# Deeper block ring for the expert FFN, slower-paced token scatter with a two-slot destination buffer, and earlier first block table

A Trainium2 kernel in raw Bass, reviewed for correctness before it was run.

## The reference

~~~python
import numpy as np
import jax
import jax.numpy as jnp
def _softmax(x, axis=-1):
    return jax.nn.softmax(x, axis=axis)
def _gelu(x):
    return jax.nn.gelu(x, approximate=True)
def _silu(x):
    return jax.nn.silu(x)
def _sigmoid(x):
    return jax.nn.sigmoid(x)
def _layernorm(x, axis=-1, eps=1e-05):
    m = jnp.mean(x, axis=axis, keepdims=True)
    v = jnp.var(x, axis=axis, keepdims=True)
    return (x - m) / jnp.sqrt(v + eps)
def _scatter_add(tgt, idx, src, axis=0):
    return tgt.at[idx].add(src)
def _segment_sum(src, seg, n):
    return jax.ops.segment_sum(src, seg, n)
kernel_name = 'mk_xattn_ffn_d1_seqx_r8_43a415'
def setup_inputs(seed: int=0):
    np.random.seed(seed)
    _w = jnp.asarray
    def _rec_inputs():
        import jax
        import jax.numpy as jnp
        _rk = jax.random.key(seed)
        x = -0.0002928 + 1 * jax.random.normal(jax.random.fold_in(_rk, 1), (128, 64, 128), jnp.float32)
        _lenS = 64 - jax.random.randint(jax.random.fold_in(_rk, 7), (128,), 0, max(1, 64 // 4) + 1, jnp.int32)
        _lenS2 = 64 - jax.random.randint(jax.random.fold_in(_rk, 8), (128,), 0, max(1, 64 // 4) + 1, jnp.int32)
        _ctx_1024P = jax.random.normal(jax.random.fold_in(_rk, 11), (128, 16, 128), jnp.float32)
        _ctx_1024c = jax.random.dirichlet(jax.random.fold_in(_rk, 511), 0.3 * jnp.ones((16,), jnp.float32), (128, 64))
        _ctx_1024t = jnp.einsum('bsk,bkd->bsd', _ctx_1024c, _ctx_1024P)
        _ctx_1024t = _ctx_1024t * jax.lax.rsqrt(jnp.mean(jnp.square(_ctx_1024t)) + 1e-12) * 0.953939
        ctx_1024 = -1.39393e-06 + 0.999914 * (_ctx_1024t + 0.3 * jax.random.normal(jax.random.fold_in(_rk, 611), (128, 64, 128), jnp.float32))
        return (x, ctx_1024)
    x, ctx_1024 = _rec_inputs()
    def _L0_xattn_setup():
        import jax, jax.numpy as jnp
        import numpy as np
        D_MODEL = 128
        NUM_HEADS = 16
        D_K = D_MODEL // NUM_HEADS
        def _split_heads(x, B, S):
            return x.reshape(B, S, NUM_HEADS, D_K).transpose(0, 2, 1, 3)
        key = jax.random.key(seed)
        ks = jax.random.split(key, 12)
        B, S, D = (2, 256, D_MODEL)
        s = 1.0 / np.sqrt(D)
        inp = {'Q': jax.random.normal(ks[0], (B, S, D), jnp.float32), 'K': jax.random.normal(ks[1], (B, S, D), jnp.float32), 'V': jax.random.normal(ks[2], (B, S, D), jnp.float32), 'Wq': jax.random.normal(ks[3], (D, D), jnp.float32) * s, 'bq': jax.random.normal(ks[4], (D,), jnp.float32) * s, 'Wk': jax.random.normal(ks[5], (D, D), jnp.float32) * s, 'bk': jax.random.normal(ks[6], (D,), jnp.float32) * s, 'Wv': jax.random.normal(ks[7], (D, D), jnp.float32) * s, 'bv': jax.random.normal(ks[8], (D,), jnp.float32) * s, 'Wo': jax.random.normal(ks[9], (D, D), jnp.float32) * s, 'bo': jax.random.normal(ks[10], (D,), jnp.float32) * s}
        return inp
    _L0_xattn_all = _L0_xattn_setup()
    _L0_xattn_in = {k: v for k, v in _L0_xattn_all.items() if k in ('Wq', 'bq', 'Wk', 'bk', 'Wv', 'bv', 'Wo', 'bo')}
    del _L0_xattn_all
    def _L0_ffn_setup():
        import jax, jax.numpy as jnp
        import numpy as np
        D_MODEL, D_FF, N_EXP = (128, 512, 8)
        key = jax.random.key(seed)
        ks = jax.random.split(key, 8)
        s = lambda fan_in: 1.0 / np.sqrt(fan_in)
        x = jax.random.normal(ks[0], (4, 256, D_MODEL), dtype=jnp.float32)
        Wr = jax.random.uniform(ks[1], (N_EXP, D_MODEL), jnp.float32, -s(D_MODEL), s(D_MODEL))
        br = jax.random.uniform(ks[2], (N_EXP,), jnp.float32, -s(D_MODEL), s(D_MODEL))
        W1 = jax.random.uniform(ks[3], (N_EXP, D_FF, D_MODEL), jnp.float32, -s(D_MODEL), s(D_MODEL))
        b1 = jax.random.uniform(ks[4], (N_EXP, D_FF), jnp.float32, -s(D_MODEL), s(D_MODEL))
        W2 = jax.random.uniform(ks[5], (N_EXP, D_MODEL, D_FF), jnp.float32, -s(D_FF), s(D_FF))
        b2 = jax.random.uniform(ks[6], (N_EXP, D_MODEL), jnp.float32, -s(D_FF), s(D_FF))
        return {'x': x, 'Wr': Wr, 'br': br, 'W1': W1, 'b1': b1, 'W2': W2, 'b2': b2}
    _L0_ffn_all = _L0_ffn_setup()
    _L0_ffn_in = {k: v for k, v in _L0_ffn_all.items() if k in ('Wr', 'br', 'W1', 'b1', 'W2', 'b2')}
    del _L0_ffn_all
    return {'x': x, 'ctx_1024': ctx_1024, 'L0_xattn_Wq': _L0_xattn_in['Wq'], 'L0_xattn_bq': _L0_xattn_in['bq'], 'L0_xattn_Wk': _L0_xattn_in['Wk'], 'L0_xattn_bk': _L0_xattn_in['bk'], 'L0_xattn_Wv': _L0_xattn_in['Wv'], 'L0_xattn_bv': _L0_xattn_in['bv'], 'L0_xattn_Wo': _L0_xattn_in['Wo'], 'L0_xattn_bo': _L0_xattn_in['bo'], 'L0_ffn_Wr': _L0_ffn_in['Wr'], 'L0_ffn_br': _L0_ffn_in['br'], 'L0_ffn_W1': _L0_ffn_in['W1'], 'L0_ffn_b1': _L0_ffn_in['b1'], 'L0_ffn_W2': _L0_ffn_in['W2'], 'L0_ffn_b2': _L0_ffn_in['b2']}
def reference(x, ctx_1024, L0_xattn_Wq, L0_xattn_bq, L0_xattn_Wk, L0_xattn_bk, L0_xattn_Wv, L0_xattn_bv, L0_xattn_Wo, L0_xattn_bo, L0_ffn_Wr, L0_ffn_br, L0_ffn_W1, L0_ffn_b1, L0_ffn_W2, L0_ffn_b2):
    import jax
    import jax.numpy as jnp
    def _L0_xattn_ref(Q, K, V, Wq, bq, Wk, bk, Wv, bv, Wo, bo):
        import jax, jax.numpy as jnp
        import numpy as np
        D_MODEL = 128
        NUM_HEADS = 16
        D_K = D_MODEL // NUM_HEADS
        def _split_heads(x, B, S):
            return x.reshape(B, S, NUM_HEADS, D_K).transpose(0, 2, 1, 3)
        B, S, D = Q.shape
        q = _split_heads(Q @ Wq.T + bq, B, S)
        k = _split_heads(K @ Wk.T + bk, B, S)
        v = _split_heads(V @ Wv.T + bv, B, S)
        scale = 1.0 / np.sqrt(D_K).astype(np.float32)
        scores = jnp.einsum('bhqd,bhkd->bhqk', q, k) * scale
        probs = jax.nn.softmax(scores, axis=-1)
        out = jnp.einsum('bhqk,bhkd->bhqd', probs, v)
        out = out.transpose(0, 2, 1, 3).reshape(B, S, D)
        return out @ Wo.T + bo
    def _L0_ffn_ref(x, Wr, br, W1, b1, W2, b2):
        import jax, jax.numpy as jnp
        import numpy as np
        D_MODEL, D_FF, N_EXP = (128, 512, 8)
        B, S, D = x.shape
        xf = x.reshape(-1, D)
        logits = xf @ Wr.T + br
        expert_idx = jnp.argmax(logits, axis=-1)
        h = jax.nn.relu(jnp.einsum('td,efd->etf', xf, W1) + b1[:, None, :])
        y = jnp.einsum('etf,edf->etd', h, W2) + b2[:, None, :]
        out = y[expert_idx, jnp.arange(xf.shape[0])]
        return out.reshape(B, S, D)
    x = x + _L0_xattn_ref(_layernorm(x, axis=-1), ctx_1024, ctx_1024, L0_xattn_Wq, L0_xattn_bq, L0_xattn_Wk, L0_xattn_bk, L0_xattn_Wv, L0_xattn_bv, L0_xattn_Wo, L0_xattn_bo)
    x = x + _L0_ffn_ref(_layernorm(x, axis=-1), L0_ffn_Wr, L0_ffn_br, L0_ffn_W1, L0_ffn_b1, L0_ffn_W2, L0_ffn_b2)
    return x
_drawn_inputs = setup_inputs
def setup_inputs(seed=0):
    import zlib
    import numpy as np
    out = dict(_drawn_inputs(seed))
    spreads = {}
    factors = {'L0_xattn_bk': 8.0, 'L0_ffn_b1': 3.258}
    for name, (base, spread) in spreads.items():
        noise = np.random.default_rng([zlib.crc32(name.encode()), seed]).standard_normal(out[name].shape)
        drawn = base * np.exp(spread * noise) if base else spread * noise
        out[name] = jnp.asarray(drawn.astype(out[name].dtype))
    for name, factor in factors.items():
        out[name] = (out[name] * factor).astype(out[name].dtype)
    return out
~~~

## The kernel before

This version passed the check below.

Parts that the change does not touch are left out, as marked.

~~~python
import concourse.bass as bass
from concourse import mybir
from contextlib import ExitStack
import numpy as np
P = 128
D = 128
SEQ = 64
BATCH = 128
TOK = BATCH * SEQ
NT = TOK // P
GT = 4
NG = NT // GT
GW = GT * P
H = 16
DK = D // H
HP = H // 2
E = 8
F = 512
FC = F // P
CAP = TOK + P
NB = TOK // P + E - 1
PADS = NB - TOK // P
ROWS = E * CAP + PADS * P
ST = 8
NS = NT // ST
RR = 8
ID, MU, RS = D, D + 1, D + 2
RW = D + 4
WEW = F + FC + D
EPS = 1e-5
SCALE = float(1.0 / np.sqrt(np.float32(DK)))
C_ID, C_TRI, C_ONE, C_OWN, C_DEN, C_SEL, C_PREF, C_BASE, C_LIM, C_BLK, C_EPS, C_1H, C_LE, C_END = np.cumsum(
    [0, P, P, P, 2 * DK, GT * 64, GT * P, E, E, NT, NB, 1, ST, E * E]).tolist()
(W_Q, W_K, W_V, W_BQ, W_BK, W_O, W_BV, W_BO, W_R, W_BR, W_END) = np.cumsum(
    [0, D, D, D, 1, 1, D, P, D, E, E]).tolist()
def constants():
    c = np.zeros((P, C_END), np.float32)
    p = np.arange(P)
    c[:, C_ID:C_ID + P] = np.eye(P)
    c[:, C_TRI:C_TRI + P] = p[:, None] < p[None, :]
    c[:, C_ONE:C_ONE + P] = 1
    for r in range(2):
        half = slice(SEQ * r, SEQ * r + SEQ)
        c[half, C_OWN + DK * r:C_OWN + DK * (r + 1)] = 1
        for t in range(GT):
            for z in range(2):
                c[half, C_DEN + 64 * t + 32 * z + 16 * z + DK * r + t:C_DEN + 64 * t + 32 * z + 16 * z + DK * (r + 1):GT] = 1
# ... lines 48 to 51 left out
    c[:, C_LIM:C_LIM + NT] = P * np.arange(NT)
    c[:, C_BLK:C_BLK + NB] = np.arange(NB)
    c[:, C_EPS] = EPS
    c[:, C_1H:C_1H + ST] = 1.5
# ... lines 56 to 60 left out
L_RD = 7
L_MUL = 8
L_X1 = 9
M_BN = L_X1 + 1
M_MOM = M_BN + ST - 1
M_SEED = 18
M_INV = (19, 20)
M_TR = L_X1 + 2
M_LG = M_TR + 1
M_TOP = 21
M_HOT = 22
M_RANK = 22
M_POS = 23
M_OUT = 23
INV_STEPS = 12
RK = 2 * P + 2 * ST * E
JS = 6
SOON = 2
STEPS = NT - ST + M_OUT - SOON + ST // 2
LAST = NT - ST + M_POS - SOON
F0 = NT + 3
J1 = 4
NB1 = (ST * (J1 + 1) * P - E * (P - 1)) // P
class Step:
    def __init__(self, it, r, ring):
        self.it, self.r, self.ring = it, r, ring
        self.n = it * ring + r
    def back(self, k):
        q, r = divmod(self.r - k, self.ring)
        return Step(self.it + q if q else self.it, r, self.ring)
    def turn(self, k):
        return self.it * (self.ring // k) + self.r // k + 1
    def batch(self, m):
# ... lines 94 to 96 left out
        return None if isinstance(j, int) and not 0 <= j < NS else j
    def routing(self, m):
        j = self.batch(m)
        if j is not None and j < JS:
# ... lines 101 to 103 left out
def need(eng, sem, value):
    if not isinstance(value, int) or value > 0:
        eng.wait_ge(sem, value)
def steps(eng, first, last, ring, body, peel=0, tail=0):
    lo = -(-max(first, peel) // ring)
    hi = (last - tail) // ring
    for n in range(first, lo * ring):
        body(Step(n // ring, n % ring, ring))
    if hi - lo > 1:
        with eng.Fori(lo, hi) as it:
# ... lines 114 to 117 left out
    for n in range(hi * ring, last):
        body(Step(n // ring, n % ring, ring))
def each_step(body):
    for n in range(STEPS):
        body(Step(n // ST, n % ST, ST))
def build(nc, x, ctxT, wts, we, w2, con, pad, ids, out):
    f32, i32 = mybir.dt.float32, mybir.dt.int32
    ALU, ACT, AX = mybir.AluOpType, mybir.ActivationFunctionType, mybir.AxisListType
    x_v = x.rearrange("(t p) d -> p t d", p=P)
    rows = nc.dram_tensor("rows", (ROWS, RW), f32).ap()
    ctx = ExitStack()
    with ctx:
        def sb(name, *shape, dt=f32):
            return ctx.enter_context(nc.sbuf_tensor(name, list(shape), dt))
        def sem(name):
            return ctx.enter_context(nc.semaphore(name))
        def sems(name, n):
            return [sem(f"{name}{i}") for i in range(n)]
        X = sb("X", P, NT, RW)
        BIG = sb("BIG", P, 3 * TOK)
        QT = BIG[:, 0:TOK]
        KT = BIG[:, TOK:2 * TOK]
        V = BIG[:, 2 * TOK:3 * TOK]
        C = sb("C", P, C_END)
        ident = C[:, C_ID:C_ID + P]
        W = sb("W", P, W_END)
        WQ, WK, WV, WO, BV = (W[:, a:a + D] for a in (W_Q, W_K, W_V, W_O, W_BV))
        BO = W[:, W_BO:W_BO + D]
        BQK = W[:, W_BQ:W_BQ + 2]
        WR, BR = W[:, W_R:W_R + E], W[:, W_BR:W_BR + E]
# ... lines 148 to 150 left out
        HALF, Y, YY = sb("HALF", P, ST), sb("Y", P, ST), sb("YY", P, ST)
        SD2 = sb("SD2", P, ST)
        LG, PREF = sb("LG", P, ST, E), sb("PREF", P, ST, E)
        TOP = sb("TOP", P, ST)
        HOT = sb("HOT", P, ST + 1, E, dt=mybir.dt.bfloat16)
        COUNT = sb("COUNT", P, 2, P, dt=mybir.dt.bfloat16)
        BASE = sb("BASE", P, E)
        BASE1 = sb("BASE1", 1, E)
        NB2 = NB - NB1
        CMP = W[0:1, W_Q:W_Q + E * max(NB1, NB2)]
        TB = W[0:1, W_BV:W_BV + 2 * NB2].rearrange("p (a n) -> p a n", a=2)
        TE = C[0:1, C_TRI:C_TRI + 10 * E].rearrange("p (a e) -> p a e", a=10)
        TI = C[0:1, C_ONE:C_ONE + 2 * E].rearrange("p (a e) -> p a e", a=2).bitcast(i32)
        TABI = sb("TABI", 1, 2, 2, NB, dt=i32)
        DONE = sb("DONE", 1, E + 1)
        POS = sb("POS", P, ST + 1, E)
        DEST = sb("DEST", P, ST)
        STAT, MS = sb("STAT", P, GT, 6), sb("MS", P, 4, GT)
        MV = sb("MV", P, 2, 2, GT)
        SD, RSTD = sb("SD", P, 2, GT), sb("RSTD", P, GT)
        KM = sb("KM", P, 2, HP, GW)
        SB = sb("SB", P, 3, H * SEQ)
        MX = sb("MX", P, 2, H)
        PT = sb("PT", P, 2, HP, P)
        XN = SB[:].rearrange("p r (t d) -> p (r t) d", d=D)[:, 0:2 * GT, :].rearrange("p (r t) d -> p r t d", r=2)
        XNT = SB[:, 1, :].rearrange("p (r w) -> p r w", r=2)
        CT = PT[:].rearrange("p r (k a) d -> p (r k) (a d)", k=2)
        VP = sb("VP", P, 2, 2, HP, 32)
        NUM = sb("NUM", P, 8, P)
        RD = sb("RD", P, 2, P)
        OT = sb("OT", P, 2, P)
        def big(at, *shape):
            n = int(np.prod(shape))
            v = BIG[:, at:at + n]
            if len(shape) == 2:
                v = v.rearrange("p (a b) -> p a b", a=shape[0])
            if len(shape) == 3:
                v = v.rearrange("p (a b c) -> p a b c", a=shape[0], b=shape[1])
            return v, at + n
        at = TOK
        PADR, at = big(at, RW)
        WE, at = big(at, E, WEW)
        assert at <= 2 * TOK
        at = 0
        RT, at = big(at, RR, RW)
        RN, at = big(at, 4, P)
        XT, at = big(at, 2, P)
        km = KM[:].rearrange("p r h k -> p (r h k)")
        W2 = km[:, 0:E * F].rearrange("p (e c d) -> p e c d", e=E, c=FC)
        WS = km[:, E * F:E * F + 4 * WEW].rearrange("p (r f) -> p r f", r=4)
        HT = SB[:, 0, :].rearrange("p (r f) -> p r f", r=2)
        YO = SB[:, 1, :].rearrange("p (r d) -> p r d", r=RR)
        assert at <= TOK
        IDS = sb("IDS", P, NT, dt=i32)
        DESTI = sb("DESTI", P, ST, dt=i32)
        CNTI = sb("CNTI", 1, E, dt=i32)
        PS = ctx.enter_context(nc.psum_tensor("PS", [P, 8 * 512], f32))
        def bank(k, n=1):
            return PS[:, 512 * k:512 * (k + n)]
        con_in, w_in, ids_in, w2_in = sem("con_in"), sem("w_in"), sem("ids_in"), sem("w2_in")
        x_in, ct_in = sems("x_in", 4), sems("ct_in", 4)
        stat_done, mv_done, sd_done, rstd_done, xn_done = (sem(n) for n in ("stat_done", "mv_done", "sd_done", "rstd_done", "xn_done"))
        xt_done, xnt_ready = sem("xt_done"), sem("xnt_ready")
        q_done, k_done, v_done = sem("q_done"), sem("k_done"), sem("v_done")
        q_kept, k_kept, v_kept = sem("q_kept"), sem("k_kept"), sem("v_kept")
        bo_mm, bo_ready, xb_done = sem("bo_mm"), sem("bo_ready"), sem("xb_done")
        zeroed, vp_clear, warm, km_first = sem("zeroed"), sem("vp_clear"), sem("warm"), sem("km_first")
        km_in = sems("km_in", 2)
        vp_done = sem("vp_done")
        s_done, mx_done, sub_done, exp_done = (sem(n) for n in ("s_done", "mx_done", "sub_done", "exp_done"))
        pt_done, pt_ready, od_done, rd_done, ot_ready = (sem(n) for n in ("pt_done", "pt_ready", "od_done", "rd_done", "ot_ready"))
        wo_done, x1_done = sem("wo_done"), sem("x1_done")
        spread_go = sem("spread_go")
        half_done, gap_done, half2, gap2 = (sem(n) for n in ("half_done", "gap_done", "half2", "gap2"))
        stat2, mv2, inv_step, scaled = (sem(n) for n in ("stat2", "mv2", "inv_step", "scaled"))
        num_kept, rdx_done, wr_mm, wr_ready = (sem(n) for n in ("num_kept", "rdx_done", "wr_mm", "wr_ready"))
        seed_step, sd2_done, inv2_done = sem("seed_step"), sem("sd2_done"), sem("inv2_done")
        id_done, xt2_done, x1t_ready = (sem(n) for n in ("id_done", "xt2_done", "x1t_ready"))
        lgp_done, lg_ready, top_done, eq_done, pref_done, best_done, hot_done = (
            sem(n) for n in ("lgp_done", "lg_ready", "top_done", "eq_done", "pref_done", "best_done", "hot_done"))
        rank_done, zero_row, pos_done, posm_done, dest_done, desti_done = (
            sem(n) for n in ("rank_done", "zero_row", "pos_done", "posm_done", "dest_done", "desti_done"))
        base_carry = sem("base_carry")
        routed, sent = sems("routed", 4), sem("sent")
        padr_in, pads_out = sem("padr_in"), sem("pads_out")
        cnt_ready, tab_step, tab_ready, early = sem("cnt_ready"), sem("tab_step"), sem("tab_ready"), sem("early")
        rt_in, ws_ready, y_out = sems("rt_in", RR), sem("ws_ready"), sems("y_out", RR)
        we_in, rn_done = sem("we_in"), sem("rn_done")
        bx_done, bxt_ready, h_done, hb_done, h_ready = (sem(n) for n in ("bx_done", "bxt_ready", "h_done", "hb_done", "h_ready"))
# ... lines 240 to 242 left out
        def _(sp):
            def load_group(s):
                def go(before):
                    if before:
                        sp.wait_ge(stat_done, s.n - 3)
                    sp.dma_start(X[:, bass.ds(s.n * GT, GT), 0:D], x_v[:, bass.ds(s.n * GT, GT), :]).then_inc(x_in[s.r], 16)
                    if isinstance(s.n, int) and s.n == 0:
                        sp.dma_start(C[:], con).then_inc(con_in, 16)
                        sp.dma_start(W[:], wts).then_inc(w_in, 16)
                        sp.dma_start(IDS[:], ids).then_inc(ids_in, 16)
                    if before:
                        sp.wait_ge(v_done, s.n - 3)
                        sp.wait_ge(k_done, s.n - 3)
                    sp.dma_start(CT[:, s.r, :], ctxT[:, bass.ds(s.n * GW, GW)]).then_inc(ct_in[s.r], 16)
                go(not isinstance(s.n, int) or s.n >= 4)
            steps(sp, 0, NG, 4, load_group, peel=4)
            sp.wait_ge(zeroed, 8)
            def spread(s):
# ... lines 261 to 263 left out
                sp.sem_inc(spread_go, 1)
                at = bass.ds(s.n * GW, GW)
                for g in range(2):
                    for j in range(HP):
                        own = slice(SEQ * g + DK * j, SEQ * g + DK * (j + 1))
                        sp.dma_start(KM[own, s.r, j, :], KT[own, at]).then_inc(km_in[s.r], 16)
            steps(sp, 1, NG, 2, spread, peel=2)
            for r in range(2):
                sp.wait_ge(km_in[r], 16 * H * (NG // 2 - 1 + r))
            sp.dma_start(PADR[:], pad).then_inc(padr_in, 16)
            sp.dma_start(WE[:], we).then_inc(we_in, 16)
            sp.wait_ge(s_done, NT - GT)
            sp.dma_start(W2, w2).then_inc(w2_in, 16)
            sp.wait_ge(padr_in, 16)
            for k in range(PADS):
                sp.dma_start(rows[E * CAP + k * P:E * CAP + (k + 1) * P, :], PADR[:]).then_inc(pads_out, 16)
            def load_block(part):
                def load(s):
                    whole = not isinstance(s.n, int)
                    if whole or s.n < NB:
                        row = sp.value_load(TABI[0:1, part, 0, bass.ds(s.n, 1)], min_val=0, max_val=ROWS - P)
                        need(sp, y_out[s.r], 16 * s.it)
                        sp.dma_start(RT[:, s.r, :], rows[bass.ds(row, P), :]).then_inc(rt_in[s.r], 16)
                return load
            sp.wait_ge(tab_ready, 1)
            sp.wait_ge(s_done, NT)
            for q in range(4):
                sp.wait_ge(routed[q], 16 * ST // 4 * (J1 + 1))
            steps(sp, 0, 3 * RR, RR, load_block(0), peel=RR)
            sp.wait_ge(cnt_ready, 1)
            for e in range(E):
                load_block(0)(Step(3, e, RR))
                end = sp.value_load(CNTI[0:1, e:e + 1], min_val=0, max_val=ROWS - P)
                sp.dma_start(rows[bass.ds(end, P), :], PADR[:]).then_inc(pads_out, 16)
            sp.wait_ge(tab_ready, 2)
            sp.wait_ge(pads_out, 16 * (PADS + E))
            for q in range(4):
                sp.wait_ge(routed[q], 16 * NT // 4)
            steps(sp, NB1, NB, RR, load_block(1), peel=NB1 + RR)
        @block.gpsimd
        def _(pool):
            pool.wait_ge(ids_in, 16)
            nc.gpsimd.tensor_copy(X[:, :, ID:ID + 1].bitcast(i32), IDS[:].unsqueeze(2)).then_inc(id_done, 1)
            nc.gpsimd.memset(X[:, :, RS + 1:RW], 0.0).then_inc(id_done, 1)
            pool.wait_ge(bo_ready, 1)
            clear = KM[:].rearrange("p r h k -> p (r h k)").rearrange("p (c w) -> p c w", c=8)
            def stage1(n):
                pool.wait_ge(xn_done, n + 1)
                g = X[:, n * GT:(n + 1) * GT, 0:D]
                nc.gpsimd.tensor_tensor(g, g, BO.unsqueeze(1).to_broadcast([P, GT, D]), ALU.add).then_inc(xb_done, 1)
                if n < 8:
                    nc.gpsimd.memset(clear[:, n, :], 0.0).then_inc(zeroed, 1)
                if n == 8:
                    nc.gpsimd.memset(VP[:], 0.0).then_inc(vp_clear, 1)
                    pool.wait_ge(zeroed, 4)
                    pool.wait_ge(k_kept, 1)
                if 8 <= n < 12:
                    for k in range(4 * (n - 8), 4 * (n - 7)):
                        g, j = divmod(k, HP)
                        own = slice(SEQ * g + DK * j, SEQ * g + DK * (j + 1))
                        pool.dma_start(KM[own, 0, j, :], KT[own, 0:GW]).then_inc(km_first, 16)
            for n in range(NG):
                stage1(n)
            pool.wait_ge(v_kept, NG)
            pool.wait_ge(vp_clear, 1)
            pool.wait_ge(id_done, 2)
            last_row, last_token = pool.to_reg(ROWS - 1), pool.to_reg(TOK - 1)
            def newton(j, first, last):
                for k in range(first, last):
                    turn, part = divmod(k, 4)
                    if part == 0:
                        op = nc.gpsimd.tensor_tensor(YY[:], Y[:], Y[:], ALU.mult)
                    elif part == 1:
                        op = nc.gpsimd.tensor_tensor(YY[:], YY[:], HALF[:], ALU.mult)
                    elif part == 2:
                        op = nc.gpsimd.tensor_tensor(YY[:], C[:, C_1H:C_1H + ST], YY[:], ALU.subtract)
                    else:
                        end = Y[:] if turn < INV_STEPS // 4 - 1 else X[:, bass.ds(j * ST, ST), RS]
                        op = nc.gpsimd.tensor_tensor(end, YY[:], Y[:], ALU.mult)
                    op.then_inc(inv_step, 1)
                    pool.wait_ge(inv_step, INV_STEPS * j + k + 1)
            def masks(s):
                j = s.batch(M_INV[0])
                if j is not None and j < JS:
                    pool.wait_ge(seed_step, 4 * j + 4)
                    newton(j, 0, 6)
                j = s.batch(M_INV[1])
                if j is not None and j < JS:
                    newton(j, 6, INV_STEPS)
                t = s.n - 1
                if 0 <= t < NT:
                    need(pool, od_done, t - 1)
                    for z in range(2):
                        dst = VP[:, t % 2].rearrange("p b (c z) m -> p (b c) z m", z=2)[:, :, z, 16 * z:16 * z + 16].rearrange("p g (r w) -> p g r w", w=DK)
                        v = V[:, bass.ds(t * P, P)].rearrange("p (g z w) -> p g z w", z=2, w=DK)[:, :, z, :].unsqueeze(2).to_broadcast([P, 8, 2, DK])
                        own = C[:, C_OWN:C_OWN + 2 * DK].rearrange("p (r w) -> p r w", w=DK).unsqueeze(1).to_broadcast([P, 8, 2, DK])
                        last = nc.gpsimd.tensor_tensor(dst, v, own, ALU.mult)
                    last.then_inc(vp_done, 1)
                j = s.routing(M_OUT)
                if j is not None:
                    pool.wait_ge(dest_done, j + 1)
                    for q in range(4):
                        need(pool, routed[q], 16 * (ST // 4) * j)
                    pool.sem_inc(sent, 1)
                    nc.gpsimd.tensor_copy(DESTI[:], DEST[:]).then_inc(desti_done, 1)
                    pool.wait_ge(desti_done, j + 1)
                    pool.sem_inc(sent, 1)
                for t in range(ST):
                    j = s.routing(M_OUT + t // 2)
                    if j is not None:
                        pool.sem_inc(sent, 1)
                        nc.gpsimd.indirect_dma_start(
                            out=rows, out_offset=bass.IndirectOffsetOnAxis(ap=DESTI[:, t:t + 1], axis=0),
                            in_=X[:, j * ST + t, :], in_offset=None,
                            bounds_check=last_row, oob_is_err=False).then_inc(routed[t % 4], 16)
            def home(s):
                pool.wait_ge(yo_ready, s.n + 1)
                pool.sem_inc(sent, 1)
                nc.gpsimd.indirect_dma_start(
                    out=out, out_offset=bass.IndirectOffsetOnAxis(ap=RT[:, s.r, ID:ID + 1].bitcast(i32), axis=0),
                    in_=YO[:, s.r, :], in_offset=None, bounds_check=last_token, oob_is_err=False).then_inc(y_out[s.r], 16)
            for n in range(STEPS):
                masks(Step(n // ST, n % ST, ST))
                if n >= F0 + 3:
                    k = n - F0 - 3
                    home(Step(k // RR, k % RR, RR))
            steps(pool, STEPS - F0 - 3, NB, RR, home)
            for r in range(RR):
                pool.wait_ge(y_out[r], 16 * len(range(r, NB, RR)))
        @block.scalar
        def _(act):
            act.wait_ge(warm, 1)
            nc.scalar.activation(MX[:, 0, 0:1], MX[:, 1, 0:1], ACT.Sqrt)
            act.wait_ge(con_in, 16)
            def root(n, dst, src, slots, mv, sd, rstd):
                need(act, rstd, n + 1 - slots)
                act.wait_ge(mv, n + 1)
                nc.scalar.activation(dst, src, ACT.Sqrt, bias=C[:, C_EPS:C_EPS + 1]).then_inc(sd, 1)
            def keep(t):
                whole = not isinstance(t.n, int)
                if whole or t.n < NG:
                    root(t.n, SD[:, t.r, :], MV[:, t.r, 1, :], 2, mv_done, sd_done, rstd_done)
                if not whole and t.n == NG - 1:
                    nc.scalar.activation(MX[:, 0, 0:1], MX[:, 1, 0:1], ACT.Exp)
                if not whole and t.n < 1:
                    return
                s = t.back(1)
                act.wait_ge(xt_done, s.n + 1)
# ... lines 412 to 415 left out
                act.wait_ge(k_done, s.n + 1)
                nc.scalar.activation(KT[:, bass.ds(s.n * GW, GW)], bank(4 + s.r), ACT.Identity, bias=BQK[:, 1:2]).then_inc(k_kept, 1)
                act.wait_ge(v_done, s.n + 1)
                nc.scalar.copy(V[:, bass.ds(s.n * GW, GW)], bank(6 + s.r)).then_inc(v_kept, 1)
                act.wait_ge(q_done, s.n + 1)
                nc.scalar.activation(QT[:, bass.ds(s.n * GW, GW)], bank(2 + s.r), ACT.Identity, bias=BQK[:, 0:1]).then_inc(q_kept, 1)
            steps(act, 0, NG + 1, 2, keep, peel=4, tail=2)
            def softmax(s):
                n = s.n
# ... lines 425 to 445 left out
                if n < NT:
                    act.wait_ge(sub_done, n + 1)
                    nc.scalar.activation(SB[:, n % 3, :], SB[:, n % 3, :], ACT.Exp, scale=SCALE).then_inc(exp_done, 1)
            def ffn(part):
                def stage(s):
                    whole = not isinstance(s.n, int)
                    if whole or 1 <= s.n < NB + 1:
                        b = s.back(1)
                        act.wait_ge(bx_done, b.n + 1)
                        need(act, h_done, b.n - 1)
                        nc.scalar.copy(XT[:, b.r % 2, :], bank(b.r % 2)[:, 0:P]).then_inc(bxt_ready, 1)
                    if whole or s.n < NB:
                        need(act, h_done, s.n - 3)
                        need(act, yx_done, s.n - 3)
                        ex = act.value_load(TABI[0:1, part, 1, bass.ds(s.n, 1)], min_val=0, max_val=E - 1)
                        nc.scalar.copy(WS[:, s.r % 4, :], WE[:, bass.ds(ex, 1), :].rearrange("p e f -> p (e f)")).then_inc(ws_ready, 1)
                    if whole or s.n >= 2:
                        b = s.back(2)
                        act.wait_ge(hb_done, b.n + 1)
                        nc.scalar.activation(HT[:, b.r % 2, :], HT[:, b.r % 2, :], ACT.Relu).then_inc(h_ready, 1)
                return stage
            for n in range(F0):
                softmax(Step(n // ST, n % ST, ST))
            act.wait_ge(we_in, 16)
            act.wait_ge(s_done, NT)
            act.wait_ge(tab_ready, 1)
            for n in range(F0, STEPS):
                k = n - F0
                ffn(0)(Step(k // RR, k % RR, RR))
                softmax(Step(n // ST, n % ST, ST))
            steps(act, STEPS - F0, NB1, RR, ffn(0))
# ... lines 477 to 479 left out
        def _(dve):
# ... lines 481 to 530 left out
            def stage3_early(s):
                j = s.routing(M_TOP)
                if j is not None:
# ... lines 534 to 542 left out
                    nc.vector.tensor_tensor(PREF[:], bank(7)[:, 2 * P + ST * E * (j % 2):2 * P + ST * E * (j % 2 + 1)].rearrange("p (t e) -> p t e", e=E),
                                            X[:, bass.ds(j * ST, ST), RS:RS + 1].to_broadcast([P, ST, E]), ALU.mult).then_inc(scaled, 1)
                    dve.wait_ge(scaled, j + 1)
                    nc.vector.tensor_tensor(LG[:], PREF[:], BR.unsqueeze(1).to_broadcast([P, ST, E]), ALU.add).then_inc(lg_ready, 1)
                    dve.wait_ge(lg_ready, j + 1)
                    nc.vector.tensor_reduce(TOP[:], LG[:], axis=AX.X, op=ALU.max).then_inc(top_done, 1)
                    dve.wait_ge(top_done, j + 1)
                    nc.vector.tensor_tensor(PREF[:], LG[:], TOP[:].unsqueeze(2).to_broadcast([P, ST, E]), ALU.is_ge).then_inc(eq_done, 1)
                j = s.routing(M_HOT)
                if j is not None:
                    dve.wait_ge(eq_done, j + 1)
                    nc.vector.tensor_tensor(LG[:], PREF[:], C[:, C_PREF:C_PREF + E].unsqueeze(1).to_broadcast([P, ST, E]), ALU.mult).then_inc(pref_done, 1)
                    dve.wait_ge(pref_done, j + 1)
                    nc.vector.tensor_reduce(TOP[:], LG[:], axis=AX.X, op=ALU.max).then_inc(best_done, 1)
                    dve.wait_ge(best_done, j + 1)
                    need(dve, rank_done, j)
# ... lines 559 to 561 left out
                if j is not None:
# ... lines 563 to 574 left out
                    need(dve, desti_done, j)
                    nc.vector.tensor_reduce(DEST[:], LG[:], axis=AX.X, op=ALU.add).then_inc(dest_done, 1)
            def stage2(s):
                n = s.n
                stage3_early(s)
                sc = bank(2 * (n % 2), 2).rearrange("p (h k) -> p h k", h=H)
                if n < NT:
                    dve.wait_ge(s_done, n + 1)
                    nc.vector.tensor_reduce(MX[:, n % 2, :], sc, axis=AX.X, op=ALU.max).then_inc(mx_done, 1)
                g, late = divmod(n - L_RD, GT)
                if late == 0 and 0 <= g < NG:
                    dve.wait_ge(od_done, GT * g + GT)
                    nc.vector.reciprocal(RD[:, g % 2, :], bank(5)[:, P * (g % 2):P * (g % 2) + P]).then_inc(rd_done, 1)
                if n < NT:
                    dve.wait_ge(mx_done, n + 1)
                    need(dve, pt_done, 2 * (n - 2))
                    nc.vector.tensor_tensor(SB[:, n % 3].rearrange("p (h k) -> p h k", h=H), sc,
                                            MX[:, n % 2, :].unsqueeze(2).to_broadcast([P, H, SEQ]), ALU.subtract).then_inc(sub_done, 1)
                need(dve, rdx_done, min(n - L_MUL + 1, NT))
                need(dve, wo_done, min(n - L_X1 + 1, NT))
                for i in range(4):
                    j = s.batch(M_LG + 2 * i)
                    if j is not None:
                        dve.wait_ge(lgp_done, 4 * j + i + 1)
                j = s.routing(M_RANK)
                if j is not None:
                    dve.wait_ge(rank_done, j + 1)
# ... lines 602 to 609 left out
            def stage3_late(s):
                for t in range(ST):
                    j = s.batch(M_BN + t)
                    if j is not None:
                        if isinstance(s.n, int):
                            dve.wait_ge(x1_done, j * ST + t + 1)
                        x1 = X[:, bass.ds(j * ST + t, 1), 0:D].rearrange("p a d -> p (a d)")
                        nc.vector.bn_stats(STAT2[:, t, :], x1).then_inc(stat2, 1)
                j = s.batch(M_MOM)
                if j is not None:
                    dve.wait_ge(stat2, ST * j + ST)
                    moments(j, STAT2, MS2, X[:, bass.ds(j * ST, ST), MU], VAR2[:], half2, gap2, mv2, (inv_step, INV_STEPS * j) if j <= JS else (sd2_done, j - JS))
                j = s.batch(M_SEED)
                if j is not None and j < JS:
                    dve.wait_ge(mv2, j + 1)
                    nc.vector.tensor_scalar(VAR2[:], VAR2[:], EPS, None, ALU.add).then_inc(seed_step, 1)
                    dve.wait_ge(seed_step, 4 * j + 1)
                    nc.vector.tensor_scalar(YY[:].bitcast(i32), VAR2[:].bitcast(i32), 1, None, ALU.logical_shift_right).then_inc(seed_step, 1)
                    dve.wait_ge(seed_step, 4 * j + 2)
                    nc.vector.tensor_scalar(Y[:].bitcast(i32), YY[:].bitcast(i32), -1.0, float(0x5f3759df), ALU.mult, ALU.add).then_inc(seed_step, 1)
                    dve.wait_ge(seed_step, 4 * j + 3)
                    nc.vector.tensor_scalar(HALF[:], VAR2[:], 0.5, None, ALU.mult).then_inc(seed_step, 1)
# ... lines 632 to 637 left out
            def row(k):
                return TE[0:1, k, :]
            FULL, UPTO, GAIN, LEFT, NEXT, ALL, REM, UPTO2, GAIN2, FIRST = range(10)
            first = C[0:1, C_BASE:C_BASE + E]
            upper = C[0:1, C_LE:C_LE + E * E].rearrange("p (a b) -> p a b", a=E)
            square = CMP[0:1, 0:E * E].rearrange("p (a b) -> p a b", a=E)
            def blocks_of(dst, base, more):
                link(nc.vector.scalar_tensor_tensor(TI[:, 0, :], base, more, first, ALU.add, ALU.subtract))
                link(nc.vector.tensor_scalar(TI[:, 1, :], TI[:, 0, :], 7, None, ALU.logical_shift_right))
                link(nc.vector.tensor_copy(row(dst), TI[:, 1, :]))
            def running_sum(dst, src):
                link(nc.vector.tensor_tensor(square, row(src).unsqueeze(1).to_broadcast([1, E, E]), upper, ALU.mult))
                link(nc.vector.tensor_reduce(row(dst), square, axis=AX.X, op=ALU.add))
            def passed(n, upto):
                past = CMP[0:1, 0:n * E].rearrange("p (i e) -> p i e", e=E)
                link(nc.vector.tensor_tensor(past, C[0:1, C_BLK:C_BLK + n].unsqueeze(2).to_broadcast([1, n, E]),
                                             row(upto).unsqueeze(1).to_broadcast([1, n, E]), ALU.is_ge))
                link(nc.vector.tensor_reduce(TB[0:1, 0, 0:n], past, axis=AX.X, op=ALU.add))
            def starts(n, gain):
                past = CMP[0:1, 0:n * E].rearrange("p (i e) -> p i e", e=E)
                link(nc.vector.tensor_tensor(past, past, row(gain).unsqueeze(1).to_broadcast([1, n, E]), ALU.mult))
                link(nc.vector.tensor_reduce(TB[0:1, 1, 0:n], past, axis=AX.X, op=ALU.add))
            def table(n):
                if n == NT - 6:
                    dve.wait_ge(early, 1)
                    blocks_of(FULL, BASE1[:], 0.0)
                if n == NT - 5:
                    running_sum(UPTO, FULL)
                if n == NT - 3:
                    passed(NB1, UPTO)
                if n == NT - 2:
                    link(nc.vector.tensor_scalar(TABI[:, 0, 1, 0:NB1], TB[0:1, 0, 0:NB1], float(E - 1), None, ALU.min))
                    link(nc.vector.tensor_scalar(row(GAIN), row(FULL), -float(P), float(CAP), ALU.mult, ALU.add))
                if n == NT:
                    starts(NB1, GAIN)
                    nc.vector.tensor_tensor(TABI[:, 0, 0, 0:NB1], TB[0:1, 1, 0:NB1], C[0:1, C_LIM:C_LIM + NB1], ALU.add).then_inc(tab_ready, 1)
                if n == NT + 5:
                    link(nc.vector.tensor_tensor(row(LEFT), row(FULL), row(UPTO), ALU.subtract))
                    link(nc.vector.tensor_scalar(row(LEFT), row(LEFT), float(NB1), 0.0, ALU.add, ALU.max))
                if n == NT + 6:
                    link(nc.vector.memset(DONE[:], 0.0))
                    link(nc.vector.tensor_tensor(DONE[:, 0:E], row(LEFT), row(FULL), ALU.min))
                    link(nc.vector.tensor_scalar(row(NEXT), DONE[:, 1:E + 1], float(P), float(CAP), ALU.mult, ALU.add))
                if n == LAST:
                    dve.wait_ge(base_carry, NS + 1)
                    nc.vector.tensor_copy(CNTI[:], BASE[0:1, :]).then_inc(cnt_ready, 1)
                    blocks_of(ALL, BASE[0:1, :], float(P - 1))
                if n == LAST + 1:
                    link(nc.vector.tensor_tensor(row(REM), row(ALL), DONE[:, 0:E], ALU.subtract))
                    running_sum(UPTO2, REM)
                    link(nc.vector.scalar_tensor_tensor(row(GAIN2), row(ALL), -float(P), row(NEXT), ALU.mult, ALU.add))
                if n == LAST + 2:
                    passed(NB - NB1, UPTO2)
                    link(nc.vector.tensor_scalar(TABI[:, 1, 1, NB1:NB], TB[0:1, 0, 0:NB - NB1], float(E - 1), None, ALU.min))
                if n == LAST + 3:
                    starts(NB - NB1, GAIN2)
                    link(nc.vector.scalar_tensor_tensor(TB[0:1, 0, 0:NB - NB1], DONE[:, 0:1].to_broadcast([1, NB - NB1]), float(P),
                                                        TB[0:1, 1, 0:NB - NB1], ALU.mult, ALU.add))
                    nc.vector.tensor_tensor(TABI[:, 1, 0, NB1:NB], TB[0:1, 0, 0:NB - NB1], C[0:1, C_LIM:C_LIM + NB - NB1], ALU.add).then_inc(tab_ready, 1)
            def ffn(s):
                whole = not isinstance(s.n, int)
                if whole or s.n < NB:
                    need(dve, bx_done, s.n - 3)
                    dve.wait_ge(rt_in[s.r], 16 * (s.it + 1))
                    nc.vector.tensor_scalar(RN[:, s.r % 4, :], RT[:, s.r, 0:D], RT[:, s.r, MU:MU + 1], RT[:, s.r, RS:RS + 1],
                                            ALU.subtract, ALU.mult).then_inc(rn_done, 1)
                if whole or 2 <= s.n < NB + 2:
                    b = s.back(2)
                    dve.wait_ge(h_done, b.n + 1)
# ... lines 707 to 711 left out
                if whole or s.n >= 3:
                    b = s.back(3)
                    need(dve, y_out[b.r], 16 * b.it)
                    dve.wait_ge(y_done, b.n + 1)
                    nc.vector.tensor_tensor(YO[:, b.r, :], bank(4 + b.r % 2)[:, 0:D],
                                            WS[:, b.r % 4, F + FC:WEW], ALU.add).then_inc(yx_done, 1)
                    dve.wait_ge(yx_done, b.n + 1)
                    nc.vector.tensor_tensor(YO[:, b.r, :], YO[:, b.r, :], RT[:, b.r, 0:D], ALU.add).then_inc(yo_ready, 1)
            dve.wait_ge(xb_done, NG)
            for n in range(F0):
                stage2(Step(n // ST, n % ST, ST))
                table(n)
            dve.wait_ge(pt_done, 2 * NT)
            dve.wait_ge(vp_done, NT)
            for n in range(F0, STEPS):
                k = n - F0
                ffn(Step(k // RR, k % RR, RR))
                stage2(Step(n // ST, n % ST, ST))
                table(n)
            steps(dve, STEPS - F0, NB + 3, RR, ffn, tail=3)
        @block.tensor
        def _(pe):
# ... lines 734 to 915 left out
def kernel(x, ctx_1024, L0_xattn_Wq, L0_xattn_bq, L0_xattn_Wk, L0_xattn_bk, L0_xattn_Wv, L0_xattn_bv,
# ... lines 917 to 938 left out
    args = [nc.dram_tensor("in_" + k, a.shape, mybir.dt.from_np(a.dtype), kind="ExternalInput").ap()
            for k, a in arrays.items()]
    out = nc.dram_tensor("out", (TOK, D), mybir.dt.float32, kind="ExternalOutput").ap()
# ... lines 942 to 945 left out
~~~

## The change

The change widens the ring of token blocks in the expert phase from 8 to 16, so that block loads run further ahead of the compute engines. The result buffer grows over a second softmax slot that is free by then. The routing scatter now sends one tile per step instead of two, and the destination indices get two slots so that one batch's indices can be written while the previous batch is still being sent. The first block table is built two steps earlier, so that loading can start sooner.

~~~diff
--- before.py
+++ after.py
@@ -22,9 +22,9 @@
 PADS = NB - TOK // P
 ROWS = E * CAP + PADS * P
 ST = 8
 NS = NT // ST
-RR = 8
+RR = 16
 ID, MU, RS = D, D + 1, D + 2
 RW = D + 4
 WEW = F + FC + D
 EPS = 1e-5
@@ -198,12 +198,12 @@
         km = KM[:].rearrange("p r h k -> p (r h k)")
         W2 = km[:, 0:E * F].rearrange("p (e c d) -> p e c d", e=E, c=FC)
         WS = km[:, E * F:E * F + 4 * WEW].rearrange("p (r f) -> p r f", r=4)
         HT = SB[:, 0, :].rearrange("p (r f) -> p r f", r=2)
-        YO = SB[:, 1, :].rearrange("p (r d) -> p r d", r=RR)
+        YO = SB[:, 1:3, :].rearrange("p s (r d) -> p (s r) d", d=D)
         assert at <= TOK
         IDS = sb("IDS", P, NT, dt=i32)
-        DESTI = sb("DESTI", P, ST, dt=i32)
+        DESTI = sb("DESTI", P, 2, ST, dt=i32)
         CNTI = sb("CNTI", 1, E, dt=i32)
         PS = ctx.enter_context(nc.psum_tensor("PS", [P, 8 * 512], f32))
         def bank(k, n=1):
             return PS[:, 512 * k:512 * (k + n)]
@@ -288,12 +288,14 @@
             sp.wait_ge(tab_ready, 1)
             sp.wait_ge(s_done, NT)
             for q in range(4):
                 sp.wait_ge(routed[q], 16 * ST // 4 * (J1 + 1))
-            steps(sp, 0, 3 * RR, RR, load_block(0), peel=RR)
+            for n in range(NB1 - E):
+                load_block(0)(Step(n // RR, n % RR, RR))
             sp.wait_ge(cnt_ready, 1)
             for e in range(E):
-                load_block(0)(Step(3, e, RR))
+                n = NB1 - E + e
+                load_block(0)(Step(n // RR, n % RR, RR))
                 end = sp.value_load(CNTI[0:1, e:e + 1], min_val=0, max_val=ROWS - P)
                 sp.dma_start(rows[bass.ds(end, P), :], PADR[:]).then_inc(pads_out, 16)
             sp.wait_ge(tab_ready, 2)
             sp.wait_ge(pads_out, 16 * (PADS + E))
@@ -362,33 +364,33 @@
                 j = s.routing(M_OUT)
                 if j is not None:
                     pool.wait_ge(dest_done, j + 1)
                     for q in range(4):
-                        need(pool, routed[q], 16 * (ST // 4) * j)
+                        need(pool, routed[q], 16 * (ST // 4) * (j - 1))
                     pool.sem_inc(sent, 1)
-                    nc.gpsimd.tensor_copy(DESTI[:], DEST[:]).then_inc(desti_done, 1)
+                    nc.gpsimd.tensor_copy(DESTI[:, j % 2, :], DEST[:]).then_inc(desti_done, 1)
                     pool.wait_ge(desti_done, j + 1)
                     pool.sem_inc(sent, 1)
                 for t in range(ST):
-                    j = s.routing(M_OUT + t // 2)
+                    j = s.routing(M_OUT + t)
                     if j is not None:
                         pool.sem_inc(sent, 1)
                         nc.gpsimd.indirect_dma_start(
-                            out=rows, out_offset=bass.IndirectOffsetOnAxis(ap=DESTI[:, t:t + 1], axis=0),
+                            out=rows, out_offset=bass.IndirectOffsetOnAxis(ap=DESTI[:, j % 2, t:t + 1], axis=0),
                             in_=X[:, j * ST + t, :], in_offset=None,
                             bounds_check=last_row, oob_is_err=False).then_inc(routed[t % 4], 16)
             def home(s):
                 pool.wait_ge(yo_ready, s.n + 1)
                 pool.sem_inc(sent, 1)
                 nc.gpsimd.indirect_dma_start(
                     out=out, out_offset=bass.IndirectOffsetOnAxis(ap=RT[:, s.r, ID:ID + 1].bitcast(i32), axis=0),
                     in_=YO[:, s.r, :], in_offset=None, bounds_check=last_token, oob_is_err=False).then_inc(y_out[s.r], 16)
-            for n in range(STEPS):
+            for n in range(STEPS + ST // 2):
                 masks(Step(n // ST, n % ST, ST))
                 if n >= F0 + 3:
                     k = n - F0 - 3
                     home(Step(k // RR, k % RR, RR))
-            steps(pool, STEPS - F0 - 3, NB, RR, home)
+            steps(pool, STEPS + ST // 2 - F0 - 3, NB, RR, home)
             for r in range(RR):
                 pool.wait_ge(y_out[r], 16 * len(range(r, NB, RR)))
         @block.scalar
         def _(act):
@@ -657,19 +659,19 @@
                 past = CMP[0:1, 0:n * E].rearrange("p (i e) -> p i e", e=E)
                 link(nc.vector.tensor_tensor(past, past, row(gain).unsqueeze(1).to_broadcast([1, n, E]), ALU.mult))
                 link(nc.vector.tensor_reduce(TB[0:1, 1, 0:n], past, axis=AX.X, op=ALU.add))
             def table(n):
-                if n == NT - 6:
+                if n == NT - 8:
                     dve.wait_ge(early, 1)
                     blocks_of(FULL, BASE1[:], 0.0)
+                if n == NT - 7:
+                    running_sum(UPTO, FULL)
                 if n == NT - 5:
-                    running_sum(UPTO, FULL)
-                if n == NT - 3:
                     passed(NB1, UPTO)
-                if n == NT - 2:
+                if n == NT - 4:
                     link(nc.vector.tensor_scalar(TABI[:, 0, 1, 0:NB1], TB[0:1, 0, 0:NB1], float(E - 1), None, ALU.min))
                     link(nc.vector.tensor_scalar(row(GAIN), row(FULL), -float(P), float(CAP), ALU.mult, ALU.add))
-                if n == NT:
+                if n == NT - 2:
                     starts(NB1, GAIN)
                     nc.vector.tensor_tensor(TABI[:, 0, 0, 0:NB1], TB[0:1, 1, 0:NB1], C[0:1, C_LIM:C_LIM + NB1], ALU.add).then_inc(tab_ready, 1)
                 if n == NT + 5:
                     link(nc.vector.tensor_tensor(row(LEFT), row(FULL), row(UPTO), ALU.subtract))
~~~

## The check

The check is the build for the chip, then a run in the instruction-level simulator with its race detector on. The run must end, and the outputs must be finite and agree with the reference within bounds. The ways it can end:

A. it passes
B. a data race: two accesses to the same memory (SBUF, PSUM or DRAM) that nothing orders, a PSUM bank conflict among them
C. a semaphore race: a wait that different increments can meet, or an increment or clear that is not ordered with a wait and can change what the wait sees
D. deadlock or hang: instructions wait on each other for ever, whether the build finds the cycle, the simulator stops, or the run times out
E. NaN or inf turns up in an output or on the way
F. wrong values: finite, but they differ from the reference by more than the check allows
G. a read of memory that was never written or still holds another tile's data, or an access out of bounds
H. the build refuses the kernel: no space, an operand or instruction that the hardware rules do not allow, or a check of the builder such as low-precision accumulation
I. the chip stops the program with an error

## The review, before the run

**Scatter semaphores `routed[0..3]` (least trust).** Each batch j issues eight indirect DMAs from Pool, and tile t increments `routed[t % 4]`. Each of the four semaphores therefore gets 2 × 16 = 32 per batch.

Before, the copy into `DESTI` waited for `16 * (ST // 4) * j`, which is everything issued so far. That wait had only one way to be met, and no later scatter existed until it had passed.

Now the wait is `need(pool, routed[q], 16 * (ST // 4) * (j - 1))`, while batch j-1 is already out on the same semaphores.
- Batch 2 copies at step 39 and waits for 32.
- By then batch 0 (t = q, q+4) and batch 1 (steps 31 to 38) have all been issued, so 64 are on their way.
- Batch 1's copy waited for 0, so nothing has ever ordered batch 0's completions before batch 1's.
- 32 can be made of batch 0's first DMA and parts of batch 1's, with batch 0's second DMA still reading `DESTI[:, 0, 4:8]`.

The Trainium skill's page "DMA: Bandwidth & Descriptors" says that DMAs in flight on one semaphore can fill each other's count, and asks for one semaphore per in-flight slot. Being on one Pool queue does not order their completions. Two `DESTI` slots on the same four semaphores break that.

**SP's wait on the same semaphores.** `sp.wait_ge(routed[q], 16 * ST // 4 * (J1 + 1))` is 160, meaning batches 0 to 4. It was exact because batch 5 could not be issued before Pool itself had seen 160. Now batch 5 (from step 63) goes out after only 128. For `routed[3]`, batch 4's t=7 goes at step 62 and batch 5's t=3 at step 66, with no wait for 160 between them. The step spacing makes a wrong value unlikely, but it is not an order. The final wait for `16 * NT // 4` = 256 is the total and is sound.

**Other DMA semaphores.** `rt_in` and `y_out` have one semaphore per ring slot. A slot is loaded again only after `need(sp, y_out[s.r], 16 * s.it)`, and DVE waits on `y_out[b.r]` before writing `YO`. These are exact with 16 slots.

**Trip counts.** NB = 71 and NB1 = 32.
- SP loads 0 to 23, then 24 to 31, then 32 to 70.
- DVE unrolls 14 and 15, loops `it` 1 to 3, and ends with 64 to 73. At `it` = 1, `b.it` is 0 for r < 3, a harmless wait for 0.
- ACT part 0 has lo = 1 and hi = 2, so it relies on the unrolled branch of `steps`, which is not shown.

**Pool steps.** The last batch starts at step 77 and its t=7 goes at 84; `range(STEPS + ST // 2)` ends at 84. `home` does 0 to 14 there and 15 to 70 after.

**Batch 5 to 6 overlap.** Batch 6 copies at 69 while batch 5 sends until 70. The slots differ, and order per semaphore is kept at issue.

**Buffers.** RT, RN and XT end at 2112 + 512 + 256 = 2880 of 8192, over QT, after `s_done` reaches NT. `YO` now covers SB slots 1 and 2; DVE first waits for `pt_done` 2·NT, so PE has read both. HT stays in slot 0. `DESTI` adds 32 bytes per partition. Sixteen more semaphores leave the total far below 256.

**Earlier table.** Its steps stay in order on DVE. Batch 4's positions are computed at step 55 and the wait on `early` is now at 56. The increment is not shown; by analogy with the `base_carry` wait at `LAST`, it should be there in time.

**Deadlock.** SP's 24th load needs block 7's store, which needs DVE's step 77. That step runs its FFN part before `cnt_ready`, so there is no cycle.

**Numerics.** Arithmetic is unchanged.

Chances: A 25%, B 7%, C 57%, D 4%, E 1%, F 2%, G 1%, H 3%, I 0%.
Forecast: C.

## The result

The version failed with a semaphore race.

~~~text
SemaphoreRace: Pool (I-1939) waits for semaphore $179 routed0 >= 32, which can be met by Pool (I-1801) (incremented it to 16), Pool (I-1834) (incremented it to 32) and also by Pool (I-1871) (incremented it to 48), Pool (I-1904) (incremented it to 64): on hardware the wait may pass after either.
~~~

## The repair

A later version passed the same check. Against the failing version:

~~~diff
--- before.py
+++ after.py
@@ -225,19 +225,19 @@
         stat2, mv2, inv_step, scaled = (sem(n) for n in ("stat2", "mv2", "inv_step", "scaled"))
         num_kept, rdx_done, wr_mm, wr_ready = (sem(n) for n in ("num_kept", "rdx_done", "wr_mm", "wr_ready"))
         seed_step, sd2_done, inv2_done = sem("seed_step"), sem("sd2_done"), sem("inv2_done")
         id_done, xt2_done, x1t_ready = (sem(n) for n in ("id_done", "xt2_done", "x1t_ready"))
         lgp_done, lg_ready, top_done, eq_done, pref_done, best_done, hot_done = (
             sem(n) for n in ("lgp_done", "lg_ready", "top_done", "eq_done", "pref_done", "best_done", "hot_done"))
         rank_done, zero_row, pos_done, posm_done, dest_done, desti_done = (
             sem(n) for n in ("rank_done", "zero_row", "pos_done", "posm_done", "dest_done", "desti_done"))
         base_carry = sem("base_carry")
-        routed, sent = sems("routed", 4), sem("sent")
+        routed, sent = sems("routed", 8), sem("sent")
         padr_in, pads_out = sem("padr_in"), sem("pads_out")
         cnt_ready, tab_step, tab_ready, early = sem("cnt_ready"), sem("tab_step"), sem("tab_ready"), sem("early")
         rt_in, ws_ready, y_out = sems("rt_in", RR), sem("ws_ready"), sems("y_out", RR)
         we_in, rn_done = sem("we_in"), sem("rn_done")
         bx_done, bxt_ready, h_done, hb_done, h_ready = (sem(n) for n in ("bx_done", "bxt_ready", "h_done", "hb_done", "h_ready"))
         y_done, yx_done, yo_ready = sem("y_done"), sem("yx_done"), sem("yo_ready")
         block = ctx.enter_context(nc.Block())
         @block.sync
         def _(sp):
@@ -281,32 +281,32 @@
                 def load(s):
                     whole = not isinstance(s.n, int)
                     if whole or s.n < NB:
                         row = sp.value_load(TABI[0:1, part, 0, bass.ds(s.n, 1)], min_val=0, max_val=ROWS - P)
                         need(sp, y_out[s.r], 16 * s.it)
                         sp.dma_start(RT[:, s.r, :], rows[bass.ds(row, P), :]).then_inc(rt_in[s.r], 16)
                 return load
             sp.wait_ge(tab_ready, 1)
             sp.wait_ge(s_done, NT)
-            for q in range(4):
-                sp.wait_ge(routed[q], 16 * ST // 4 * (J1 + 1))
+            for q in range(8):
+                sp.wait_ge(routed[q], 16 * ST // 4 * ((J1 + 2 - q // 4) // 2))
             for n in range(NB1 - E):
                 load_block(0)(Step(n // RR, n % RR, RR))
             sp.wait_ge(cnt_ready, 1)
             for e in range(E):
                 n = NB1 - E + e
                 load_block(0)(Step(n // RR, n % RR, RR))
                 end = sp.value_load(CNTI[0:1, e:e + 1], min_val=0, max_val=ROWS - P)
                 sp.dma_start(rows[bass.ds(end, P), :], PADR[:]).then_inc(pads_out, 16)
             sp.wait_ge(tab_ready, 2)
             sp.wait_ge(pads_out, 16 * (PADS + E))
-            for q in range(4):
-                sp.wait_ge(routed[q], 16 * NT // 4)
+            for q in range(8):
+                sp.wait_ge(routed[q], 16 * NT // 8)
             steps(sp, NB1, NB, RR, load_block(1), peel=NB1 + RR)
         @block.gpsimd
         def _(pool):
             pool.wait_ge(ids_in, 16)
             nc.gpsimd.tensor_copy(X[:, :, ID:ID + 1].bitcast(i32), IDS[:].unsqueeze(2)).then_inc(id_done, 1)
             nc.gpsimd.memset(X[:, :, RS + 1:RW], 0.0).then_inc(id_done, 1)
             pool.wait_ge(bo_ready, 1)
             clear = KM[:].rearrange("p r h k -> p (r h k)").rearrange("p (c w) -> p c w", c=8)
             def stage1(n):
@@ -359,31 +359,31 @@
                         dst = VP[:, t % 2].rearrange("p b (c z) m -> p (b c) z m", z=2)[:, :, z, 16 * z:16 * z + 16].rearrange("p g (r w) -> p g r w", w=DK)
                         v = V[:, bass.ds(t * P, P)].rearrange("p (g z w) -> p g z w", z=2, w=DK)[:, :, z, :].unsqueeze(2).to_broadcast([P, 8, 2, DK])
                         own = C[:, C_OWN:C_OWN + 2 * DK].rearrange("p (r w) -> p r w", w=DK).unsqueeze(1).to_broadcast([P, 8, 2, DK])
                         last = nc.gpsimd.tensor_tensor(dst, v, own, ALU.mult)
                     last.then_inc(vp_done, 1)
                 j = s.routing(M_OUT)
                 if j is not None:
                     pool.wait_ge(dest_done, j + 1)
                     for q in range(4):
-                        need(pool, routed[q], 16 * (ST // 4) * (j - 1))
+                        need(pool, routed[4 * (j % 2) + q], 16 * (ST // 4) * (j // 2))
                     pool.sem_inc(sent, 1)
                     nc.gpsimd.tensor_copy(DESTI[:, j % 2, :], DEST[:]).then_inc(desti_done, 1)
                     pool.wait_ge(desti_done, j + 1)
                     pool.sem_inc(sent, 1)
                 for t in range(ST):
                     j = s.routing(M_OUT + t)
                     if j is not None:
                         pool.sem_inc(sent, 1)
                         nc.gpsimd.indirect_dma_start(
                             out=rows, out_offset=bass.IndirectOffsetOnAxis(ap=DESTI[:, j % 2, t:t + 1], axis=0),
                             in_=X[:, j * ST + t, :], in_offset=None,
-                            bounds_check=last_row, oob_is_err=False).then_inc(routed[t % 4], 16)
+                            bounds_check=last_row, oob_is_err=False).then_inc(routed[4 * (j % 2) + t % 4], 16)
             def home(s):
                 pool.wait_ge(yo_ready, s.n + 1)
                 pool.sem_inc(sent, 1)
                 nc.gpsimd.indirect_dma_start(
                     out=out, out_offset=bass.IndirectOffsetOnAxis(ap=RT[:, s.r, ID:ID + 1].bitcast(i32), axis=0),
                     in_=YO[:, s.r, :], in_offset=None, bounds_check=last_token, oob_is_err=False).then_inc(y_out[s.r], 16)
             for n in range(STEPS + ST // 2):
                 masks(Step(n // ST, n % ST, ST))
                 if n >= F0 + 3:
~~~

## Which parts matter

Each of these was run through the same check:

- only the part of the repair at lines 290 to 291 (from `for q in range(4):`) of the failing version: was refused by the build ("IndexError: list index out of range /   line 944, in kernel: build(nc, *args, out) /   line 242, in build: @block.sync")
- only the part of the repair at lines 302 to 303 (from `for q in range(4):`) of the failing version: was refused by the build ("IndexError: list index out of range /   line 944, in kernel: build(nc, *args, out) /   line 242, in build: @block.sync")
- only the part of the repair at lines 368 to 368 (from `need(pool, routed[q], 16 * (ST // 4) * (j - 1))`) of the failing version: was refused by the build ("IndexError: list index out of range /   line 944, in kernel: build(nc, *args, out) /   line 305, in build: @block.gpsimd")
- only the part of the repair at lines 380 to 380 (from `bounds_check=last_row, oob_is_err=False).then_inc(routed[t % 4], 16)`) of the failing version: was refused by the build ("IndexError: list index out of range /   line 944, in kernel: build(nc, *args, out) /   line 305, in build: @block.gpsimd")
- the repair without its part at lines 234 to 234 (from `routed, sent = sems("routed", 4), sem("sent")`) of the failing version: was refused by the build ("IndexError: list index out of range /   line 944, in kernel: build(nc, *args, out) /   line 242, in build: @block.sync")
- the repair without its part at lines 290 to 291 (from `for q in range(4):`) of the failing version: deadlocked ("DeadlockException: Deadlock detected! / simulate(): machine quiescent with 6 timeline(s) still parked — deadlock: /   core 0 I-10624: parked on SemWait { wait: SyncWait { sync_type: semaphore, id: 154, ant_name: Some("scaled"), wait_mode: sem_ge_imm, wait_value: Some(7), wait_reg: None }, receive_overhead_ns: 12 }")

## Why

**The fault.** Two lines on Pool cause it. One is the loosened wait `need(pool, routed[q], 16 * (ST // 4) * (j - 1))`. The other is the increment `.then_inc(routed[t % 4], 16)`, which the change left as it was.

With eight tiles on four semaphores, each batch adds 2 × 16 = 32 to each semaphore. `routed[0]` gets tiles 0 and 4 of every batch.

For j = 0 and j = 1 the wait value is not positive, so `need` emits nothing. The first real wait is at j = 2, with 16 × 2 × 1 = 32, which is the value in the message.

Counted in Pool's code order, these increments of `routed[0]` stand before that wait:
- batch 0, tiles 0 and 4, to 16 and 32 (I-1801 and I-1834);
- batch 1, tiles 0 and 4, to 48 and 64 (I-1871 and I-1904).

The wait is meant to say "batch 0 is done, so slot 0 of `DESTI` may be written". Nothing orders batch 1's completions after batch 0's. A count of 32 may therefore include batch 1's DMAs while one of batch 0's is still open.

The earlier version was exact because it waited for `16 * (ST // 4) * j`, all that had been issued, before more went out.

**The repair.** It gives each slot its own four semaphores. Line 380 increments `routed[4 * (j % 2) + t % 4]`. Line 368 waits on the same set for `16 * (ST // 4) * (j // 2)`. Batch j waits for every earlier batch of its own parity, and the next batch of that parity is issued only after that wait. Each value can then be met in one way only. This cures the fault: the wait again proves what the slot's reuse needs, and batch j-1 may stay in flight.

Lines 234, 290 to 291 and 302 to 303 follow from this:
- Line 234 makes eight semaphores. The four single-part runs without it, and the repair without it, all ended in "list index out of range".
- Lines 290 to 291 wait for 96 on the even set (batches 0, 2, 4) and 64 on the odd set (batches 1, 3). With the old loop the run deadlocked. SP wants 160 on `routed[0..3]`, which then only ever reach 4 × 32 = 128.
- That SP wait stands before SP's first block load. DVE's first `ffn` call needs `rt_in[0]` from that load, and at step 67 it comes before `stage2`. By the visible step arithmetic (48 + 21 - 2 = 67), batch 6's `scaled` increment falls in that `stage2`. This fits the printed waiter on `scaled` at 7. Which engine that waiter belongs to is not shown.
- Lines 302 to 303 wait for 128 on each of eight. The old 256 could not be reached (arithmetic, not run).

In the failing version SP's wait for 160 was also inexact, since batch 5 went out after Pool had waited only for 128. The printed message names only Pool's wait.

Putting the factor j back is not a way out. At j = 6 (step 69) Pool would wait for 192 on `routed[2]`. Batch 5's tile 6 is issued in that same step after the wait, so the count stops at 176 and Pool would block itself (not run).

The wider ring, the new `YO` view and the earlier table have nothing to do with it, since the repair leaves them alone. No run separates lines 368 and 380 once eight semaphores exist.

## On a chip

It could do harm: the Trainium skill's page "DMA: Bandwidth & Descriptors" says two DMAs in flight on one semaphore can fill each other's count, and reports stale data from this on trn2. Here Pool could rewrite a `DESTI` slot, or SP could load `rows`, before an earlier scatter is complete. Whether wrong values would follow is not shown, because the older batch is several steps ahead and nothing shown says when the indirect DMA reads its indices.

## The review in hindsight

The forecast was right, and so was the place. The deciding step was to ask what else had been issued when the wait for 32 ran: "By then batch 0 (t = q, q+4) and batch 1 (steps 31 to 38) have all been issued, so 64 are on their way." The tool lists exactly those four increments of `routed0`, at the same batch 2 wait. The review also found SP's wait for 160 inexact, and the repair rewrites that wait too.

One sentence was loose. "Sixteen more semaphores leave the total far below 256" was not counted. The two tool messages give `scaled` the id 154 and `routed0` the id 179, which matches numbering one by one in code order. Continued to `yo_ready`, that reaches 232, and counted back to `con_in` it starts at 100. The kernel's own semaphores are then 133, well below 256 as a count, but only about two dozen ids are left above them; what holds the ids below 100 is not shown. It did not affect the result.

## What to carry to other kernels

When a buffer goes from one slot to two and the reuse wait is loosened by one batch, check whether the completion semaphore was split as well. If batch j-1 is in flight on the semaphore that is to prove batch j-2 done, and nothing orders its issue after batch j-2's completion, the count can be made of the wrong increments. Give each slot its own semaphores, then recompute every other wait on them: here, with one consumer's old wait left in place, the run deadlocked.
